# A change to a kernel

A Trainium2 kernel in raw Bass. Each change is traced through the code before it is run; then its result is given, and at the end why.

## The inputs

The reference program's inputs, by name, type and shape:

~~~text
L0_attn_a_x: float32 [16, 512, 128]
L0_attn_a_Wqk: float32 [128, 256]
L0_attn_a_bqk: float32 [256]
L0_attn_a_Wv: float32 [128, 128]
L0_attn_a_bv: float32 [128]
L0_attn_a_Wn: float32 [128, 16]
L0_attn_a_bn: float32 [16]
L0_attn_a_Wo: float32 [128, 128]
L0_attn_a_bo: float32 [128]
L0_attn_b_wq: float32 [128, 128]
L0_attn_b_bq: float32 [128]
L0_attn_b_wk: float32 [128, 128]
L0_attn_b_bk: float32 [128]
L0_attn_b_wv: float32 [128, 128]
L0_attn_b_bv: float32 [128]
L0_attn_b_wo: float32 [128, 128]
L0_attn_b_bo: float32 [128]
L0_ffn_router_w: float32 [128, 16]
L0_ffn_gate_w: float32 [16, 128, 128]
L0_ffn_up_w: float32 [16, 128, 128]
L0_ffn_down_w: float32 [16, 128, 128]
~~~

## The kernel

This version passes the check below. Parts that the changes do not touch are left out, as marked.

~~~python
from contextlib import ExitStack
import concourse.bass as bass
from concourse import mybir
F32 = mybir.dt.float32
BF16 = mybir.dt.bfloat16
I32 = mybir.dt.int32
U32 = mybir.dt.uint32
ALU = mybir.AluOpType
ACT = mybir.ActivationFunctionType
AX = mybir.AxisListType
P = 128
D = 128
H = 16
DH = D // H
GH = 4
NG = H // GH
E = 16
K = 2
B = 16
SEQ = 512
TB = SEQ // P
T = B * SEQ
NT = T // P
# ... lines 24 to 36 left out
TOPU = 6
QG = P // NG
# ... lines 39 to 44 stand in the diff
CALLS = B + 3
LNMAX = -(-K * CAP // UR)
def build(nc, w, out):
    ctx = ExitStack()
    with ctx:
        def sb(name, shape, dt=F32):
            return ctx.enter_context(nc.sbuf_tensor(name, shape, dt))
        def pb(name):
            return ctx.enter_context(nc.psum_tensor(name, [P, 512], F32))
        def sem(name):
            return ctx.enter_context(nc.semaphore(name))
# ... lines 56 to 58 left out
        sent = sb("sent", [P, NT * K])
# ... lines 60 to 70 left out
        a_wo = sb("a_wo", [P, D])
        b_wq = sb("b_wq", [P, D])
# ... lines 73 to 81 stand in the diff
        ones = sb("ones", [P, P])
        zeros = sb("zeros", [P, UT * D])
        onesb = sb("onesb", [P, P], BF16)
        before = sb("before", [P, P], BF16)
        causal = sb("causal", [P, P])
        block8 = sb("block8", [P, P])
        headpos = sb("headpos", [P, H, DH])
        headof = sb("headof", [P, H])
        inturn = sb("inturn", [P, GH])
# ... lines 91 to 110 left out
        xna = sb("xna", [P, TB, D])
        xnT = sb("xnT", [P, SEQ])
        xnf = [sb(f"xnf{h}", [P, TB, D]) for h in range(2)]
        xfT = sb("xfT", [P, SEQ])
# ... lines 115 to 161 left out
        apart = [sb(f"apart{h}", [P, GH, SEQ]) for h in range(2)]
# ... lines 163 to 166 left out
        hid = [sb(f"hid{h}", [P, GT, D]) for h in range(2)]
        hidT = [sb(f"hidT{h}", [P, GT, D]) for h in range(2)]
# ... lines 169 to 175 stand in the diff
        VSTEP = D + DH
        stm = [sb(f"stm{h}", [P, D]) for h in range(2)]
        ctxT = sb("ctxT", [P, SEQ])
        smax = [sb(f"smax{h}", [P, TB, H]) for h in range(2)]
        mT = sb("mT", [H, SEQ])
        m8 = sb("m8", [H, SLOTU])
        m8i = sb("m8i", [H, SLOTU], U32)
        m8f = sb("m8f", [H, SLOTU])
        idg = sb("idg", [H, H, SLOTU])
        idc = sb("idc", [P, 1])
        qsel = sb("qsel", [P, P])
# ... lines 187 to 189 left out
        ainv = sb("ainv", [P, 1])
        cxm = sb("cxm", [P, P])
        cwo = sb("cwo", [P, D])
        pair = [ctx.enter_context(nc.psum_tensor(f"pair{i}", [P, 2, 512], F32)) for i in range(RING)]
        bank = [pb(f"bank{i}") for i in range(2)] + [pair[i // 2][:, i % 2, :] for i in range(2 * RING)]
        names = ("w_in w_in2 vm_zero consts1 consts2 consts3 headof_done kbias_done qbias_done ms0 ms1 wnr x_in0 x_in1 bias_added " + " ".join(f"{k}_{n}" for k in ("att", "ffn") for n in "xn_ready tp_done xT_ready".split()) + " stats moments rs rstd_ready "
                 ""
                 "x1_ready logits_done lmax_done lsub_done lexp_done lsum_done linv_done top_done topi_done topf_done oneh_done "
                 "rank_done rkoh_done rk_done ohnew_done ohsum_done keep_done sbase_done soff_done sval_done sgo_done slots_ready "
                 "w_ready sent0 sent1 counts_done tb table_done tables zeroed stored_all "
# ... lines 200 to 206 stand in the diff
        block = ctx.enter_context(nc.Block())
        def tiles_of(b):
# ... lines 209 to 212 left out
        def settle(eng):
            eng.sem_inc(s["settled"], 1)
        AHEAD = 16
        def each_batch(eng, body):
            body(0, 0, 0, last=False)
            with eng.Fori(0, B // 2 - 2) as i:
# ... lines 219 to 224 stand in the diff
            eng.wait_ge(s["tables"], 2 * layer + 1)
            for e in experts:
                row = eng.value_load(tails[0:1, e:e + 1], min_val=0, max_val=DUMMY - UR)
                eng.dma_start(disp[bass.ds(row, UR), :].rearrange("(p a) d -> p (a d)", a=UT),
                              zeros[:, :]).then_inc(s["zeroed"], 16)
        @block.sync
        def _(sp):
            for h in range(2):
                sp.sem_inc(s[f"y_out{h}"], AHEAD)
            for dst, src in ((a_wq[:, :], w["a_Wqk"][:, 0:D]), (a_wk[:, :], w["a_Wqk"][:, D:2 * D]),
# ... lines 235 to 243 left out
                sp.dma_start(dst, src).then_inc(s["w_in"], 16)
# ... lines 245 to 251 left out
            for dst, src in ((gu_w[:, :, 0:D], w["f_gate"].rearrange("e d h -> d e h")),
                             (gu_w[:, :, D:2 * D], w["f_up"].rearrange("e d h -> d e h")),
                             (dn_w[:, :, :], w["f_down"].rearrange("e d h -> d e h")),
                             (b_wq[:, :], w["b_wqT"]), (b_wk[:, :], w["b_wkT"]),
# ... lines 256 to 263 stand in the diff
                for h in range(2):
                    x_ahead(i, h)
# ... lines 266 to 268 left out
            def experts(layer):
# ... lines 270 to 272 left out
                for h in range(2):
                    sp.wait_ge(s[f"sent{h}"], 16 * TB * K * (B // 2) * (layer + 1))
# ... lines 275 to 310 left out
        def _(pool):
            pool.sem_inc(s["xnf_free"], 2)
# ... lines 313 to 339 left out
            pool.affine_select(out=bv, in_=bv, compare_op=ALU.is_ge, fill=0.0, base=0,
                               pattern=[[-DH, H], [0, DH]], channel_multiplier=1).then_inc(s["ms1"], 1)
# ... lines 342 to 353 left out
            def send(g, i, h):
                pool.wait_ge(s["slots_ready"], g + 1)
                settle(pool)
                for j in range(TB):
                    for k in range(K):
                        pool.indirect_dma_start(
# ... lines 360 to 365 stand in the diff
                pool.wait_ge(s["slg_ready"], g + 1)
                settle(pool)
# ... lines 368 to 375 left out
            def add_bias(b, g, row):
# ... lines 377 to 379 left out
                pool.tensor_tensor(xb, xb, row[:, :].unsqueeze(1).to_broadcast([P, TB, D]), ALU.add).then_inc(s["bias_added"], 1)
            pool.wait_ge(s["w_in"], 16 * 13)
            def masked_v(b, h, c, first=False):
                pool.wait_ge(s["tok_ready"], 2 * b + 2)
                if not first:
                    pool.wait_ge(s["pv_done"], (b - 1) * UA + GH * (c + 1))
                settle(pool)
                dst = vm[:, c, :].rearrange("p (j x) -> p j x", x=VSTEP)[:, :, 0:D].rearrange(
                    "p j (g y) -> p j g y", y=GH * DH)[:, :, :, 0:DH]
                src = toks[h][:, c, D:2 * D].rearrange("p (g j d) -> p j g d", g=NG, j=GH)
                pool.tensor_copy(dst, src).then_inc(s["vm_ready"], 1)
            def attention_a(b, u, h, last=True, next=True, fetch=True):
                if next:
                    for c in range(TB - 1):
                        masked_v(b + 1, 1 - h, c)
# ... lines 395 to 400 stand in the diff
            for c in range(TB):
# ... lines 402 to 408 stand in the diff
            fetch(1, 1)
            fetched(0, 1)
            def selected_rows(b):
# ... lines 412 to 430 stand in the diff
                for h in range(2):
                    fetch(2 * i + h + 1 + B, 1 - h)
                    fetched(i + B // 2, h)
            fetch(2 * B - 1, 1)
# ... lines 435 to 437 left out
        def _(act):
            act.sem_inc(s["hidT_ready"], 1)
            act.wait_ge(s["w_in"], 16 * 13)
            act.activation(a_wnr[:, :].rearrange("p (h d) -> p h d", h=H),
                           a_wn[:, :].unsqueeze(2).to_broadcast([P, H, DH]), ACT.Copy).then_inc(s["wnr"], 1)
            act.activation(cols[:, 2:3], cols[:, 5:6], ACT.Copy, scale=-1.0).then_inc(s["wnr"], 1)
            act.wait_ge(s["wnr"], 2)
# ... lines 445 to 459 stand in the diff
            act.wait_ge(s["kbias_done"], 1)
            def front_a(b, h):
                turned(b, "att", xnT, bank[3])
                act.wait_ge(s["n_done"], b + 1)
                act.activation(einv[:, :], bank[3][:, :], ACT.Exp, bias=cols[:, 2:3], scale=-1.0).then_inc(s["einv_ready"], 1)
                act.wait_ge(s["k_done"], b + 1)
                for j in range(GH):
                    last = act.activation(apart[h][:, j, :], bank[3][:, :], ACT.Identity, bias=kbias[:, j:j + 1],
                                          scale=inturn[:, j:j + 1])
                last.then_inc(s["kT_ready"], 1)
            def context_a(b):
                act.wait_ge(s["pv_done"], b * UA + UA)
                act.activation(ctxT[:, :], bank[1][:, :], ACT.Copy).then_inc(s["ctxT_ready"], 1)
# ... lines 473 to 490 left out
            def experts(layer):
                base = layer * GROUPS
                def xT(g, h):
                    act.wait_ge(s["xe_tp"], g + 1 + base)
                    act.activation(xeT[h][:, :, :].rearrange("p j d -> p (j d)"), bank[0][:, :], ACT.Copy).then_inc(s["xeT_ready"], 1)
# ... lines 496 to 501 left out
                def hT(g, h):
                    act.wait_ge(s["hid_tp"], g + 1 + base)
                    act.activation(hidT[h][:, :, :].rearrange("p j d -> p (j d)"), bank[1][:, :], ACT.Copy).then_inc(s["hidT_ready"], 1)
# ... lines 505 to 519 left out
                silu(GROUPS - 1, 1)
# ... lines 521 to 536 stand in the diff
                               accum_out=asum[:, 0:1]).then_inc(s["aexp_done"], 1)
            def largest(b):
                act.wait_ge(s["mT_done"], b + 1)
                act.activation(mT[:, :], bank[0][0:H, :], ACT.Copy, scale=SCALE).then_inc(s["mTs_done"], 1)
# ... lines 541 to 572 stand in the diff
            apply_norm(B - 1, 2 * B - 1, xnf[1], "ffn", 0, B + 2 + CALLS)
            finish(B - 1)
            experts(1)
        @block.vector
        def _(dve):
            dve.sem_inc(s["y_ready"], 1)
            dve.sem_inc(s["rk_done"], 1)
            dve.wait_ge(s["consts2"], 1)
            dve.tensor_reduce(headof[:, :], headpos[:, :, :], AX.X, ALU.add).then_inc(s["headof_done"], 1)
            dve.wait_ge(s["headof_done"], 1)
            dve.tensor_reduce(inturn[:, :], headof[:, :].rearrange("p (g j) -> p j g", j=GH), AX.X,
                              ALU.add).then_inc(s["consts3"], 1)
            dve.wait_ge(s["consts3"], 1)
            dve.wait_ge(s["w_in"], 16 * 13)
            dve.tensor_scalar(kbias[:, :], inturn[:, :], cols[:, 1:2], None, ALU.mult).then_inc(s["kbias_done"], 1)
# ... lines 588 to 593 left out
            def row_moments(call, W):
                dve.wait_ge(s["stats"], call + 1)
# ... lines 596 to 599 left out
                dve.wait_ge(s["moments"], call + 1)
                dve.tensor_scalar(lnv[:, 0:W], mv[:, 0:W, 1], EPS, None, ALU.add).then_inc(s["rs"], 1)
                dve.tensor_scalar(lnh[:, 0:W], mv[:, 0:W, 1], EPS, -0.5, ALU.add, ALU.mult)
                dve.wait_ge(s["rs"], call * 11 + 1)
                dve.tensor_scalar(lny[0][:, 0:W].bitcast(I32), lnv[:, 0:W].bitcast(I32), -0.5, float(0x5f3759df),
                                  ALU.mult, ALU.add).then_inc(s["rs"], 1)
            def newton(call, W, steps):
                for r in steps:
                    y, z = lny[r % 2], (lny[1 - r % 2] if r < 2 else rstd)
                    dve.wait_ge(s["rs"], call * 11 + 2 + 3 * r)
                    dve.tensor_tensor(lnt[:, 0:W], y[:, 0:W], y[:, 0:W], ALU.mult).then_inc(s["rs"], 1)
                    dve.wait_ge(s["rs"], call * 11 + 3 + 3 * r)
                    dve.tensor_tensor(lnu[:, 0:W], lnt[:, 0:W], lnh[:, 0:W], ALU.mult).then_inc(s["rs"], 1)
                    dve.wait_ge(s["rs"], call * 11 + 4 + 3 * r)
                    dve.scalar_tensor_tensor(out=z[:, 0:W], in0=lnu[:, 0:W], scalar=1.5, in1=y[:, 0:W],
                                             op0=ALU.add, op1=ALU.mult).then_inc(s["rs"], 1)
            def row_shift(call, W):
                dve.wait_ge(s["rs"], call * 11 + 11)
                dve.scalar_tensor_tensor(out=nmr[:, 0:W], in0=mv[:, 0:W, 0], scalar=-1.0, in1=rstd[:, 0:W],
                                         op0=ALU.mult, op1=ALU.mult).then_inc(s["rstd_ready"], 1)
# ... lines 620 to 632 left out
            def route_max(g, at):
                lg = at[:, 0:TB * E].rearrange("p (t e) -> p t e", e=E)
                dve.wait_ge(s["logits_done"], g + 1)
                dve.tensor_reduce(lmax[:, :], lg, AX.X, ALU.max).then_inc(s["lmax_done"], 1)
                dve.wait_ge(s["lmax_done"], g + 1)
                dve.tensor_tensor(lsub[:, :, :], lg, lmax[:, :].unsqueeze(2).to_broadcast([P, TB, E]),
                                  ALU.subtract).then_inc(s["lsub_done"], 1)
            def route_top(g):
                dve.wait_ge(s["lexp_done"], g + 1)
                settle(dve)
                for j in range(TB):
                    last = dve.max(top8[:, j, :], lexp[:, j, :])
                last.then_inc(s["top_done"], 1)
                dve.tensor_reduce(lsum[:, :], lexp[:, :, :], AX.X, ALU.add).then_inc(s["lsum_done"], 1)
                dve.wait_ge(s["top_done"], g + 1)
                settle(dve)
                for j in range(TB):
                    last = dve.max_index(top8i[:, j, :], top8[:, j, :], lexp[:, j, :])
                last.then_inc(s["topi_done"], 1)
                dve.wait_ge(s["lsum_done"], g + 1)
                dve.reciprocal(linv[:, :], lsum[:, :]).then_inc(s["linv_done"], 1)
                dve.wait_ge(s["topi_done"], g + 1)
                dve.tensor_copy(topf[:, :, :], top8i[:, :, 0:K]).then_inc(s["topf_done"], 1)
                dve.wait_ge(s["linv_done"], g + 1)
                dve.tensor_tensor(topw[:, :, :], top8[:, :, 0:K], linv[:, :].unsqueeze(2).to_broadcast([P, TB, K]), ALU.mult)
                dve.wait_ge(s["topf_done"], g + 1)
                for k in range(K):
                    last = dve.tensor_tensor(oneh[:, :, k, :], eiota[:, :].unsqueeze(1).to_broadcast([P, TB, E]),
                                             topf[:, :, k:k + 1].to_broadcast([P, TB, E]), ALU.is_equal)
                last.then_inc(s["oneh_done"], 1)
                dve.wait_ge(s["oneh_done"], g + 1)
                dve.tensor_reduce(ohnew[:, :], oneh[:, :, :, :].rearrange("p t k e -> p (k e) t"), AX.X,
                                  ALU.add).then_inc(s["ohnew_done"], 1)
                dve.tensor_scalar(sbase[:, :, :], topf[:, :, :], float(SPAN), None, ALU.mult).then_inc(s["sbase_done"], 1)
            def route_rows(b, g, h, at):
# ... lines 668 to 673 left out
                dve.tensor_reduce(rank[:, :, :].rearrange("p t k -> p (t k)"), rkoh[:, :, :], AX.X, ALU.add).then_inc(s["rk_done"], 1)
# ... lines 675 to 828 left out
            def add_choice(b, h, k, done):
                for j in range(TB):
                    xb = xs[:, b * TB + j, :]
                    last = dve.scalar_tensor_tensor(out=xb, in0=yg[h][:, K * j + k, :],
                                                    scalar=wts[:, bass.ds((b * TB + j) * K + k, 1)], in1=xb,
                                                    op0=ALU.mult, op1=ALU.add)
# ... lines 835 to 840 left out
                add_choice(b, h, 1, s["combined"])
# ... lines 842 to 859 stand in the diff
                dve.max(m8[:, :], mT[:, :]).then_inc(s["m8_done"], 1)
                dve.wait_ge(s["m8_done"], b + 1)
                settle(dve)
                dve.max_index(m8i[:, :], m8[:, :], mT[:, :]).then_inc(s["m8i_done"], 1)
                dve.wait_ge(s["m8i_done"], b + 1)
                dve.tensor_copy(m8f[:, 0:TOPU], m8i[:, 0:TOPU]).then_inc(s["m8f_done"], 1)
                dve.wait_ge(s["m8f_done"], b + 1)
                dve.tensor_tensor(idg[:, :, :], headrow[:, :, :], m8f[:, :].unsqueeze(1).to_broadcast([H, H, SLOTU]),
                                  ALU.mult).then_inc(s["idg_done"], 1)
            def selections(b):
                dve.wait_ge(s["idx_done"], b + 1)
                dve.tensor_copy(idc[:, :], bank[1][:, P:P + 1]).then_inc(s["idc_done"], 1)
                dve.tensor_tensor(selT[:, :, :], bank[1][:, 0:P].unsqueeze(1).to_broadcast([P, TB, P]),
# ... lines 873 to 880 stand in the diff
                dve.wait_ge(s["amax_done"], b + 1)
                dve.tensor_scalar(aneg[:, :], amax[:, :], -SCALE, None, ALU.mult).then_inc(s["aneg_done"], 1)
            def context(b):
                dve.wait_ge(s["aexp_done"], b + 1)
                dve.reciprocal(ainv[:, :], asum[:, :]).then_inc(s["ainv_done"], 1)
                dve.wait_ge(s["cx_done"], b + 1)
                dve.tensor_tensor(cxm[:, :], bank[1][:, 0:P], block8[:, :], ALU.mult).then_inc(s["cx_ready"], 1)
# ... lines 888 to 938 stand in the diff
            dve.wait_ge(s["combined"], 1)
# ... lines 940 to 950 stand in the diff
            selected_q(b)
# ... lines 952 to 955 left out
            norm(B + 2 + CALLS, b)
            route_max(b + B, bank[1])
            route_top(b + B)
# ... lines 959 to 973 left out
        def _(pe):
            def turn(n, kind, src, dst=bank[0]):
                pe.wait_ge(s[kind + "_xn_ready"], n + 1)
                for j in range(TB):
                    last = pe.transpose(dst[:, j * P:(j + 1) * P], src[:, j, :], ident[:, :])
                last.then_inc(s[kind + "_tp_done"], 1)
            def logits(g, lg):
                pe.wait_ge(s["ffn_xT_ready"], g + 1)
                for j in range(TB):
                    last = pe.matmul(lg[:, j * E:(j + 1) * E], xfT[:, j * P:(j + 1) * P], rt_w[:, :], start=True, stop=True)
                last.then_inc(s["logits_done"], 1)
            def ranks(g, lg):
                pe.wait_ge(s["oneh_done"], g + 1)
                KE = K * E
                rk = lg[:, P:2 * P]
                pe.matmul(rk.rearrange("p (t n) -> p t n", n=KE), onesb[:, :],
                          ohsum[:, :].unsqueeze(1).to_broadcast([P, TB, KE]), start=True, stop=False)
                for j in range(TB - 1):
                    pe.matmul(lg[:, P + (j + 1) * KE:2 * P].rearrange("p (t n) -> p t n", n=KE), onesb[:, :],
                              oneh[:, j, :, :].rearrange("p k e -> p (k e)").unsqueeze(1).to_broadcast([P, TB - 1 - j, KE]),
                              start=False, stop=False)
                pe.matmul(rk, before[:, :], oneh[:, :, :, :].rearrange("p t k e -> p (t k e)"), start=False,
                          stop=True).then_inc(s["rank_done"], 1)
# ... lines 997 to 999 left out
            def project_nq(b, first=False):
                pe.wait_ge(s["att_xT_ready"], b + 1)
                pe.matmul(bank[3][:, :], a_wnr[:, :], xnT[:, :], start=True, stop=True).then_inc(s["n_done"], 1)
                if not first:
                    pe.wait_ge(s["rk_done"], b - 1)
                pe.matmul(bank[0][:, :], a_wq[:, :], xnT[:, :], start=True, stop=True).then_inc(s["q_done"], 1)
            def project_k(b):
                pe.wait_ge(s["einv_ready"], b + 1)
                pe.matmul(bank[3][:, :], a_wk[:, :], xnT[:, :], start=True, stop=True).then_inc(s["k_done"], 1)
# ... lines 1009 to 1018 left out
            def scores_a(b, h, m, first):
# ... lines 1020 to 1022 left out
                for j in range(GH):
                    for q in range(2):
                        at = slice(QG * (g + q), QG * (g + q + 1))
# ... lines 1026 to 1036 left out
            def values(b, h, m):
# ... lines 1038 to 1044 left out
                for j in range(GH):
                    for q in range(2):
                        at = QG * (g + q)
# ... lines 1048 to 1052 left out
            def out_a(b):
                pe.wait_ge(s["ctxT_ready"], b + 1)
                pe.wait_ge(s["rk_done"], b + 1)
# ... lines 1056 to 1099 left out
            ranks(b, bank[0])
# ... lines 1101 to 1105 left out
                    last = pe.matmul(bank[1][0:1, n * UNITS:(n + 1) * UNITS], src[:, 0:1], ident[:, 0:UNITS], start=True, stop=True)
                last.then_inc(s["table_done"], 1)
# ... lines 1108 to 1114 stand in the diff
                        last = pe.transpose(bank[0][:, j * P:(j + 1) * P], xe[r][:, j, :], ident[:, :])
                    last.then_inc(s["xe_tp"], 1)
# ... lines 1117 to 1167 left out
            def project_q(n):
                pe.wait_ge(s["att_xT_ready"], n + B + 1)
                pe.matmul(bank[0][:, :], b_wq[:, :], xnT[:, :], start=True, stop=True).then_inc(s["bproj_done"], 1)
            def project_k(n):
                pe.wait_ge(s["qm_ready"], n + 1)
                pe.matmul(bank[0][:, :], b_wk[:, :], xnT[:, :], start=True, stop=True).then_inc(s["bproj_done"], 1)
            def project_tokens(n, half):
                if half:
                    pe.wait_ge(s["btok_ready"], 2 * n + 1)
                else:
                    pe.wait_ge(s["bkT_ready"], n + 1)
                for j in range(2):
                    t = 2 * half + j
                    last = pe.matmul(bank[0][:, j * 2 * D:(j + 1) * 2 * D], xnT[:, t * P:(t + 1) * P], b_wqv[:, :],
                                     start=True, stop=True)
# ... lines 1183 to 1199 stand in the diff
            def spread_indices(b):
                pe.wait_ge(s["idg_done"], b + 1)
                idr = idg[:, :, :].rearrange("h a u -> h (a u)")
                pe.matmul(bank[1][:, 0:P], ones[0:H, :], idr, start=True, stop=True)
                pe.matmul(bank[1][:, P:P + 1], idr, ones[0:H, 0:1], start=True, stop=True).then_inc(s["idx_done"], 1)
            def select_q(b, h):
                pe.wait_ge(s["sel_done"], b + 1)
                pe.wait_ge(s["btok_ready"], 2 * b + 2)
                for t in range(TB):
                    last = pe.matmul(bank[1][:, 0:P], toks[h][:, t, 0:D], selT[:, t, :], start=(t == 0), stop=(t == TB - 1))
# ... lines 1210 to 1216 stand in the diff
                    last = pe.transpose(bank[1][:, t * P:(t + 1) * P], aexp[:, t * P:(t + 1) * P], ident[:, :])
                last.then_inc(s["aeT_done"], 1)
            def context(b, h):
                pe.wait_ge(s["aeT_ready"], b + 1)
                for t in range(TB):
                    last = pe.matmul(bank[1][:, 0:P], toks[h][:, t, D:2 * D], aexpT[:, t * P:(t + 1) * P], start=(t == 0), stop=(t == TB - 1))
                last.then_inc(s["cx_done"], 1)
            def context_out(b):
                pe.wait_ge(s["cx_ready"], b + 1)
                pe.matmul(bank[1][:, 0:D], cxm[:, :], b_wo[:, :], start=True, stop=True).then_inc(s["cw_done"], 1)
            def scatter_context(b):
                pe.wait_ge(s["selrow_done"], b + 1)
                pe.wait_ge(s["cw_ready"], b + 1)
# ... lines 1230 to 1281 stand in the diff
            turn_exp(b)
            context(b, 1)
            context_out(b)
            scatter_context(b)
            turn(b + B, "ffn", xnf[1])
            logits(b + B, bank[1])
            ranks(b + B, bank[1])
# ... lines 1289 to 1310 left out
~~~

## The check

Each version is built for the chip and then run in the instruction-level simulator with its race detector on. The run must end, and the outputs must be finite and agree with the reference within bounds. A version can fail by a data race, a semaphore race, a deadlock, NaN or inf, wrong values, a read of memory that it has not written, or a refusal by the build. The simulator fills memory that was never written with NaN and refuses most reads of bytes that still belong to an earlier tile.

## Change 1, to the kernel above

~~~diff
--- before.py
+++ after.py
@@ -39,6 +39,8 @@
 UA = TB * NG
 RING = 3
 PAIRS = TB * H // 2
+HALF = SEQ // 2
+LOWEST = -3.0e38
 SLOTU = 8
 EPS = 1e-5
 SCALE = float(DH) ** -0.5
@@ -73,9 +75,8 @@
         b_wk = sb("b_wk", [P, D])
         b_wqv = sb("b_wqv", [P, 2 * D])
         b_wo = sb("b_wo", [P, D])
-        cols = sb("cols", [P, 6])
+        cols = sb("cols", [P, 7])
         a_kvb = sb("a_kvb", [P, 2 * D])
-        b_qvb = sb("b_qvb", [P, 2 * D])
         a_bo = sb("a_bo", [P, D])
         b_bo = sb("b_bo", [P, D])
         ident = sb("ident", [P, P])
@@ -169,7 +170,10 @@
         ye = [sb(f"ye{h}", [P, GT, D]) for h in range(2)]
         einv = sb("einv", [P, SEQ])
         qTs = [sb(f"qT{h}", [P, SEQ]) for h in range(2)]
-        kTs = [sb(f"kT{h}", [P, SEQ]) for h in range(2)]
+        kTs = [sb(f"kT{h}", [P, SEQ + HALF]) for h in range(2)]
+        rel = [sb(f"rel{n}", [P, 2, HALF]) for n in range(RING)]
+        voutb = sb("voutb", [P, D])
+        vbias = sb("vbias", [P, P])
         pT = [sb(f"pT{n}", [P, GH, P]) for n in range(4)]
         selT, sel, aexp, aexpT = pT[0], *(t[:, :, :].rearrange("p a b -> p (a b)") for t in pT[1:])
         toks = [sb(f"tok{h}", [P, TB, 2 * D]) for h in range(2)]
@@ -200,7 +204,7 @@
                  "xe_in0 xe_in1 xe_tp xeT_ready gu_done silu_done hid_done hid_tp hidT_ready y_done y_ready xe_in2 xe_in3 y_out0 y_out1 "
                  "slg_ready got0 got1 comb0 combined "
                  "n_done q_done k_done kv_done einv_ready qT_ready kT_ready tok_ready vm_ready pv_done sc_done pT_ready state_done stm_ready ctxT_ready o_done "
-                 "bproj_done tokproj_done btok_ready qm_ready bkT_ready selrow_done bsc_done bmax_done mT_done mTs_done m8_done m8i_done m8f_done idg_done "
+                 "bproj_done tokproj_done btok_ready qm_ready bkT_ready selrow_done bsc_done relu_done bmax_done kdiff_done vbias_done vout_done voutb_done mT_done mTs_done m8_done m8i_done m8f_done idg_done "
                  "idx_done idc_done sel_done qsel_done qsel_ready att_done amax_done aneg_done aexp_done aeT_done aeT_ready cx_done cx_ready "
                  "cw_done ainv_done cw_ready bo_done x_out settled xnf_free fetched")
         s = {n: sem(n) for n in names.split()}
@@ -219,6 +223,14 @@
                 body(2 * i + 1, i, 1)
                 body(2 * i + 2, i + 1, 0)
             body(B - 3, B // 2 - 2, 1)
+            body(B - 2, B // 2 - 1, 0, fetch=False)
+            body(B - 1, B // 2 - 1, 1, next=False, fetch=False)
+        def each_batch_b(eng, body):
+            body(0, 0, 0, last=False, before=False)
+            body(1, 0, 1, before=False)
+            with eng.Fori(0, B // 2 - 2) as i:
+                body(2 * i + 2, i + 1, 0)
+                body(2 * i + 3, i + 1, 1)
             body(B - 2, B // 2 - 1, 0, fetch=False)
             body(B - 1, B // 2 - 1, 1, next=False, fetch=False)
         def clear_tails(eng, layer, experts):
@@ -256,8 +268,7 @@
                              (b_wqv[:, 0:D], w["b_wqT"]), (b_wqv[:, D:2 * D], w["b_wvT"]), (b_wo[:, :], w["b_woT"]),
                              (cols[:, 3:4], w["b_bq"].rearrange("(p a) -> p a", a=1)),
                              (cols[:, 4:5], w["b_bk"].rearrange("(p a) -> p a", a=1)),
-                             (b_qvb[:, 0:D], w["b_bq"].rearrange("(a n) -> a n", a=1).to_broadcast([P, D])),
-                             (b_qvb[:, D:2 * D], w["b_bv"].rearrange("(a n) -> a n", a=1).to_broadcast([P, D])),
+                             (cols[:, 6:7], w["b_bv"].rearrange("(p a) -> p a", a=1)),
                              (b_bo[:, :], w["b_bo"].rearrange("(a n) -> a n", a=1).to_broadcast([P, D]))):
                 sp.dma_start(dst, src).then_inc(s["w_in2"], 16)
             with sp.Fori(1, B // 2 - 1) as i:
@@ -360,6 +371,7 @@
                             out=disp, out_offset=bass.IndirectOffsetOnAxis(ap=sli[h][:, K * j + k:K * j + k + 1], axis=0),
                             in_=xnf[h][:, j, :], in_offset=None, bounds_check=DUMMY - 1, oob_is_err=False,
                         ).then_inc(s[f"sent{h}"], 16)
+            def sent(i, h):
                 pool.wait_ge(s[f"sent{h}"], (i + 1) * 16 * TB * K)
                 pool.sem_inc(s["xnf_free"], 1)
             def fetch(g, h):
@@ -395,6 +407,7 @@
                 add_bias(b, b, a_bo)
                 if last:
                     send(b - 1, u + h - 1, 1 - h)
+                    sent(u + h - 1, 1 - h)
                 if next:
                     masked_v(b + 1, 1 - h, TB - 1)
             pool.wait_ge(s["vm_zero"], 1)
@@ -402,7 +415,8 @@
                 masked_v(0, 0, c, True)
             each_batch(pool, attention_a)
             send(B - 1, B // 2 - 1, 1)
-            pool.wait_ge(s["w_in2"], 16 * 13)
+            sent(B // 2 - 1, 1)
+            pool.wait_ge(s["w_in2"], 16 * 12)
             pool.wait_ge(s["stored_all"], 1)
             fetch(0, 0)
             fetched(0, 0)
@@ -412,19 +426,31 @@
                 pool.wait_ge(s["idc_done"], b + 1)
                 settle(pool)
                 pool.tensor_scalar(sel[:, :], tokrow[:, :], idc[:, 0:1], None, ALU.is_equal).then_inc(s["selrow_done"], 1)
-            def body(b, u, h, last=True, next=True, fetch_=True):
+            def key_differences(n, k):
+                pool.wait_ge(s["bkT_ready"], n + 1)
+                settle(pool)
+                pool.tensor_tensor(kTs[k][:, SEQ:], kTs[k][:, 0:HALF], kTs[k][:, HALF:SEQ], ALU.subtract).then_inc(s["kdiff_done"], 1)
+            def body(b, u, h, last=True, next=True, fetch_=True, before=True):
                 if fetch_:
                     fetch(b + 2, h)
+                if before:
+                    send(b - 2 + B, u - 1 + B // 2, h)
                 if last:
                     selected_rows(b - 1)
                 if fetch_:
                     fetched(u + 1, h)
                 add_bias(b, b + B, b_bo)
-                if last:
-                    send(b - 1 + B, u + h - 1 + B // 2, 1 - h)
-            each_batch(pool, lambda b, u, h, last=True, next=True, fetch=True: body(b, u, h, last, next, fetch))
+                if next:
+                    key_differences(b + 1, 1 - h)
+                if before:
+                    sent(u - 1 + B // 2, h)
+            key_differences(0, 0)
+            each_batch_b(pool, lambda b, u, h, last=True, next=True, fetch=True, before=True: body(b, u, h, last, next, fetch, before))
+            send(2 * B - 2, B - 1, 0)
+            sent(B - 1, 0)
             selected_rows(B - 1)
             send(2 * B - 1, B - 1, 1)
+            sent(B - 1, 1)
             pool.wait_ge(s["stored_all"], 2)
             fetch(B, 0)
             with pool.Fori(0, B // 2 - 1) as i:
@@ -445,15 +471,17 @@
             def turned(n, kind, dst, src=bank[0]):
                 act.wait_ge(s[kind + "_tp_done"], n + 1)
                 act.activation(dst[:, :], src[:, :], ACT.Copy).then_inc(s[kind + "_xT_ready"], 1)
-            def apply_norm(b, n, dst, kind, q, call):
-                act.wait_ge(s["rstd_ready"], call + 1)
-                if kind == "ffn":
-                    act.wait_ge(s["xnf_free"], n + 1)
-                for j in range(TB):
+            def apply_norm(b, n, dst, kind, q, call, tiles=range(TB)):
+                if 0 in tiles:
+                    act.wait_ge(s["rstd_ready"], call + 1)
+                    if kind == "ffn":
+                        act.wait_ge(s["xnf_free"], n + 1)
+                for j in tiles:
                     at = q * TB + j
                     last = act.activation(dst[:, j, :], xs[:, b * TB + j, :], ACT.Identity, bias=nmr[:, at:at + 1],
                                           scale=rstd[:, at:at + 1])
-                last.then_inc(s[kind + "_xn_ready"], 1)
+                if TB - 1 in tiles:
+                    last.then_inc(s[kind + "_xn_ready"], 1)
             def route_exp(g):
                 act.wait_ge(s["lsub_done"], g + 1)
                 act.activation(lexp[:, :, :], lsub[:, :, :], ACT.Exp).then_inc(s["lexp_done"], 1)
@@ -521,16 +549,18 @@
                 hT(GROUPS - 2, 0)
                 hT(GROUPS - 1, 1)
             experts(0)
-            act.wait_ge(s["w_in2"], 16 * 13)
-            def masked_q(n, k):
-                act.wait_ge(s["bproj_done"], 2 * n + 1)
-                for j in range(GH):
+            act.wait_ge(s["w_in2"], 16 * 12)
+            def masked_q(n, k, turns=range(GH)):
+                if 0 in turns:
+                    act.wait_ge(s["bproj_done"], 2 * n + 1)
+                for j in turns:
                     last = act.activation(apart[k][:, j, :], bank[0][:, :], ACT.Identity, bias=qbias[:, j:j + 1],
                                           scale=inturn[:, j:j + 1])
-                last.then_inc(s["qm_ready"], 1)
+                if GH - 1 in turns:
+                    last.then_inc(s["qm_ready"], 1)
             def keys(n, k):
                 act.wait_ge(s["bproj_done"], 2 * n + 2)
-                act.activation(kTs[k][:, :], bank[0][:, :], ACT.Identity, bias=cols[:, 4:5]).then_inc(s["bkT_ready"], 1)
+                act.activation(kTs[k][:, 0:SEQ], bank[0][:, :], ACT.Identity, bias=cols[:, 4:5]).then_inc(s["bkT_ready"], 1)
             def selected_exp(b):
                 act.wait_ge(s["aneg_done"], b + 1)
                 act.activation(aexp[:, :], bank[1][:, :], ACT.Exp, bias=aneg[:, 0:1], scale=SCALE,
@@ -541,32 +571,55 @@
             def turned_exp(b):
                 act.wait_ge(s["aeT_done"], b + 1)
                 act.activation(aexpT[:, :], bank[1][:, :], ACT.Copy).then_inc(s["aeT_ready"], 1)
+            def queries_values(n, k, half):
+                act.wait_ge(s["tokproj_done"], 2 * n + half + 1)
+                act.activation(toks[k][:, 2 * half:2 * half + 2, :].rearrange("p t n -> p (t n)"), bank[0][:, :],
+                               ACT.Copy).then_inc(s["btok_ready"], 1)
+            def first_half_above(b, n):
+                act.wait_ge(s["bsc_done"], b * PAIRS + n + 1)
+                act.activation(rel[n % RING][:, :, :], pair[n % RING][:, :, HALF:SEQ], ACT.Relu).then_inc(s["relu_done"], 1)
+            def body(b, u, h, last=True, next=True, fetch=True, before=True):
+                for n in range(PAIRS):
+                    first_half_above(b, n)
+                    if before and n == 0:
+                        turned(b - 2 + B, "ffn", xfT)
+                    if before and n == 2:
+                        route_exp(b - 2 + B)
+                    if last and n == 3:
+                        largest(b - 1)
+                    if next and n == 6:
+                        turned(b + 1 + B, "att", xnT)
+                    if next and n in (9, 10):
+                        masked_q(b + 1, 1 - h, range(2 * (n - 9), 2 * (n - 8)))
+                    if next and n == 13:
+                        keys(b + 1, 1 - h)
+                    if last and n == 15:
+                        selected_exp(b - 1)
+                    if last and n == 17:
+                        turned_exp(b - 1)
+                    if next and n == 18:
+                        queries_values(b + 1, 1 - h, 0)
+                    if next and n == 21:
+                        queries_values(b + 1, 1 - h, 1)
+                    if last and n in (29, 30):
+                        apply_norm(b - 1, b - 1 + B, xnf[1 - h], "ffn", 0, b + 2 + CALLS, range(2 * (n - 29), 2 * (n - 28)))
+                    if fetch and n in (30, 31):
+                        apply_norm(b + 2, b + 2 + B, xna, "att", int(last), b + 2 + CALLS, range(2 * (n - 30), 2 * (n - 29)))
             def finish(b):
                 turned(b + B, "ffn", xfT)
                 route_exp(b + B)
-            def body(b, u, h, last=True, next=True, fetch=True):
-                if last:
-                    largest(b - 1)
-                if next:
-                    turned(b + 1 + B, "att", xnT)
-                    masked_q(b + 1, 1 - h)
-                    keys(b + 1, 1 - h)
-                if last:
-                    selected_exp(b - 1)
-                    turned_exp(b - 1)
-                if last:
-                    apply_norm(b - 1, b - 1 + B, xnf[1 - h], "ffn", 0, b + 2 + CALLS)
-                if fetch:
-                    apply_norm(b + 2, b + 2 + B, xna, "att", int(last), b + 2 + CALLS)
-                if last:
-                    finish(b - 1)
             apply_norm(0, B, xna, "att", 0, CALLS)
             act.wait_ge(s["qbias_done"], 1)
+            act.wait_ge(s["vout_done"], 1)
+            act.activation(voutb[:, :], bank[1][:, 0:D], ACT.Copy).then_inc(s["voutb_done"], 1)
             turned(B, "att", xnT)
             masked_q(0, 0)
             keys(0, 0)
+            for half in range(2):
+                queries_values(0, 0, half)
             apply_norm(1, B + 1, xna, "att", 0, CALLS + 1)
-            each_batch(act, body)
+            each_batch_b(act, body)
+            finish(B - 2)
             largest(B - 1)
             selected_exp(B - 1)
             turned_exp(B - 1)
@@ -842,18 +895,19 @@
             tables(0)
             experts(0)
             dve.wait_ge(s["w_ready"], B)
-            dve.wait_ge(s["w_in2"], 16 * 13)
+            dve.wait_ge(s["w_in2"], 16 * 12)
             dve.tensor_scalar(qbias[:, :], inturn[:, :], cols[:, 3:4], None, ALU.mult).then_inc(s["qbias_done"], 1)
+            dve.tensor_scalar(vbias[:, :], block8[:, :], cols[:, 6:7], None, ALU.mult).then_inc(s["vbias_done"], 1)
             indices(0, 0)
-            def q_and_v(b, h, half):
-                dve.wait_ge(s["tokproj_done"], 2 * b + half + 1)
-                dve.tensor_tensor(toks[h][:, 2 * half:2 * half + 2, :], bank[0][:, :].rearrange("p (t n) -> p t n", t=2),
-                                  b_qvb[:, :].unsqueeze(1).to_broadcast([P, 2, 2 * D]), ALU.add).then_inc(s["btok_ready"], 1)
             def largest(b, h, n):
-                dve.wait_ge(s["bsc_done"], b * PAIRS + n + 1)
+                dve.wait_ge(s["relu_done"], b * PAIRS + n + 1)
+                settle(dve)
                 t, j, a = n // (H // 2), n % (H // 2) // 2, n % 2
-                two = smax[h][:, t, :].rearrange("p (a q j) -> p a q j", a=2, q=2)[:, a, :, j]
-                dve.tensor_reduce(two, pair[n % RING][:, :, :], AX.X, ALU.max).then_inc(s["bmax_done"], 1)
+                for q in range(2):
+                    head = (2 * a + q) * GH + j
+                    dve.tensor_tensor_reduce(out=rel[n % RING][:, q, :], in0=pair[n % RING][:, q, 0:HALF], in1=rel[n % RING][:, q, :],
+                                             scale=1.0, scalar=LOWEST, op0=ALU.add, op1=ALU.max,
+                                             accum_out=smax[h][:, t, head:head + 1]).then_inc(s["bmax_done"], 1)
             def top_queries(b):
                 dve.wait_ge(s["mTs_done"], b + 1)
                 settle(dve)
@@ -873,8 +927,10 @@
                                   tokcol[:, :].unsqueeze(2).to_broadcast([P, TB, P]), ALU.is_equal).then_inc(s["sel_done"], 1)
             def selected_q(b):
                 dve.wait_ge(s["qsel_done"], b + 1)
-                dve.tensor_tensor(qsel[:, :].rearrange("p (h u) -> p h u", h=H), bank[1][:, 0:P].rearrange("p (h u) -> p h u", h=H),
-                                  headof[:, :].unsqueeze(2).to_broadcast([P, H, SLOTU]), ALU.mult).then_inc(s["qsel_ready"], 1)
+                dve.scalar_tensor_tensor(out=qsel[:, :].rearrange("p (h u) -> p h u", h=H),
+                                         in0=bank[1][:, 0:P].rearrange("p (h u) -> p h u", h=H), scalar=cols[:, 3:4],
+                                         in1=headof[:, :].unsqueeze(2).to_broadcast([P, H, SLOTU]), op0=ALU.add,
+                                         op1=ALU.mult).then_inc(s["qsel_ready"], 1)
             def selected_max(b):
                 dve.wait_ge(s["att_done"], b + 1)
                 dve.tensor_reduce(amax[:, :], bank[1][:, :], AX.X, ALU.max).then_inc(s["amax_done"], 1)
@@ -888,51 +944,48 @@
             def context_out(b):
                 dve.wait_ge(s["cw_done"], b + 1)
                 dve.wait_ge(s["ainv_done"], b + 1)
-                dve.tensor_scalar(cwo[:, :], bank[1][:, 0:D], ainv[:, 0:1], None, ALU.mult).then_inc(s["cw_ready"], 1)
+                dve.scalar_tensor_tensor(out=cwo[:, :], in0=bank[1][:, 0:D], scalar=ainv[:, 0:1], in1=voutb[:, :],
+                                         op0=ALU.mult, op1=ALU.add).then_inc(s["cw_ready"], 1)
             def residual(b):
                 dve.wait_ge(s["bias_added"], b + B + 1)
                 dve.wait_ge(s["bo_done"], b + 1)
                 xb = xs[:, tiles_of(b), :]
                 dve.tensor_tensor(xb, xb, bank[1][:, :].rearrange("p (t d) -> p t d", t=TB), ALU.add).then_inc(s["x1_ready"], 1)
                 dve.wait_ge(s["x1_ready"], b + B + 1)
-            def body(b, u, h, last=True, next=True, fetch=True):
+            def body(b, u, h, last=True, next=True, fetch=True, before=True):
                 for n in range(PAIRS):
                     largest(b, h, n)
                     if fetch and n == 0:
                         indices(b + 2, h)
-                    if last and n == 2:
+                    if before and n == 1:
+                        route_max(b - 2 + B, bank[1])
+                    if before and n == 3:
+                        route_top(b - 2 + B)
+                    if last and n == 4:
                         top_queries(b - 1)
-                    if last and n == 4:
+                    if before and n == 6:
+                        route_rows(b - 2, b - 2 + B, h, bank[1])
+                    if last and n == 8:
                         selections(b - 1)
-                    if last and n == 7:
+                    if last and n == 10:
                         selected_q(b - 1)
-                    if last and n == 10:
+                    if last and n == 13:
                         selected_max(b - 1)
-                    if last and n == 14:
+                    if last and n == 18:
                         context(b - 1)
-                    if next and n == 15:
-                        q_and_v(b + 1, 1 - h, 0)
-                    if last and n == 17:
+                    if last and n == 21:
                         context_out(b - 1)
-                    if fetch and n == 18:
+                    if fetch and n == 22:
                         add_first(b + 2, h, b + 2)
-                    if next and n == 18:
-                        q_and_v(b + 1, 1 - h, 1)
-                    if fetch and n == 19:
+                    if fetch and n == 23:
                         add_second(b + 2, h, b + 2)
-                    if last and n == 20:
+                    if last and n == 24:
                         residual(b - 1)
-                    if fetch and n == 20:
+                    if fetch and n == 24:
                         dve.wait_ge(s["combined"], b + 3)
-                    if 20 <= n < 24:
+                    if 24 <= n < 28:
                         norm(b + 2 + CALLS, *([b - 1] if last else []), *([b + 2] if fetch else []),
-                             parts=((0,), (1,), (2,), (3, 4))[n - 20])
-                    if last and n == 27:
-                        route_max(b - 1 + B, bank[1])
-                    if last and n == 28:
-                        route_top(b - 1 + B)
-                    if last and n == 31:
-                        route_rows(b - 1, b - 1 + B, 1 - h, bank[1])
+                             parts=((0,), (1,), (2,), (3, 4))[n - 24])
             indices(1, 1)
             add_first(0, 0, 0)
             add_second(0, 0, 0)
@@ -940,11 +993,14 @@
             norm(CALLS, 0)
             add_first(1, 1, 1)
             add_second(1, 1, 1)
-            for half in range(2):
-                q_and_v(0, 0, half)
+            dve.wait_ge(s["voutb_done"], 1)
             dve.wait_ge(s["combined"], 2)
             norm(CALLS + 1, 1)
-            each_batch(dve, body)
+            each_batch_b(dve, body)
+            b = B - 2
+            route_max(b + B, bank[1])
+            route_top(b + B)
+            route_rows(b, b + B, 0, bank[1])
             b = B - 1
             top_queries(b)
             selections(b)
@@ -1108,7 +1164,7 @@
             def experts(layer):
                 base = layer * GROUPS
                 pe.wait_ge(s["tables"], 2 * (layer + 1))
-                pe.wait_ge(s["w_in2"], 16 * 13)
+                pe.wait_ge(s["w_in2"], 16 * 12)
                 def turn_x(g, r, i):
                     pe.wait_ge(s[f"xe_in{r}"], (i + 1 + layer * (GROUPS // NX)) * 16 * GU)
                     for j in range(GT):
@@ -1183,17 +1239,17 @@
                 last.then_inc(s["tokproj_done"], 1)
             def scores(b, h, n, first):
                 t, j, a = n // (H // 2), n % (H // 2) // 2, n % 2
-                if n >= RING:
-                    pe.wait_ge(s["bmax_done"], b * PAIRS + n - RING + 1)
-                elif not first:
-                    pe.wait_ge(s["bmax_done"], b * PAIRS - (PAIRS - 1 - n) % RING)
                 for q in range(2):
+                    if n >= RING:
+                        pe.wait_ge(s["bmax_done"], 2 * (b * PAIRS + n - RING) + q + 1)
+                    elif not first:
+                        pe.wait_ge(s["bmax_done"], 2 * (b * PAIRS - (PAIRS - 1 - n) % RING) + q - 1)
                     at = slice(QG * (2 * a + q), QG * (2 * a + q + 1))
-                    last = pe.matmul(pair[n % RING][:, q, :], apart[h][at, j, t * P:(t + 1) * P], kTs[h][at, :],
+                    last = pe.matmul(pair[n % RING][:, q, :], apart[h][at, j, t * P:(t + 1) * P], kTs[h][at, HALF:],
                                      start=True, stop=True)
                 last.then_inc(s["bsc_done"], 1)
             def turn_largest(b, h):
-                pe.wait_ge(s["bmax_done"], b * PAIRS + PAIRS)
+                pe.wait_ge(s["bmax_done"], 2 * (b * PAIRS + PAIRS))
                 for t in range(TB):
                     last = pe.transpose(bank[0][0:H, t * P:(t + 1) * P], smax[h][:, t, :], ident[:, :])
                 last.then_inc(s["mT_done"], 1)
@@ -1210,7 +1266,7 @@
                 last.then_inc(s["qsel_done"], 1)
             def selected_scores(b, h):
                 pe.wait_ge(s["qsel_ready"], b + 1)
-                pe.matmul(bank[1][:, :], qsel[:, :], kTs[h][:, :], start=True, stop=True).then_inc(s["att_done"], 1)
+                pe.matmul(bank[1][:, :], qsel[:, :], kTs[h][:, 0:SEQ], start=True, stop=True).then_inc(s["att_done"], 1)
             def turn_exp(b):
                 pe.wait_ge(s["aexp_done"], b + 1)
                 for t in range(TB):
@@ -1230,52 +1286,62 @@
                 for t in range(TB):
                     last = pe.matmul(bank[1][:, t * D:(t + 1) * D], sel[:, t * P:(t + 1) * P], cwo[:, :], start=True, stop=True)
                 last.then_inc(s["bo_done"], 1)
-            def body(b, u, h, last=True, next=True, fetch=True):
+            def body(b, u, h, last=True, next=True, fetch=True, before=True):
                 pe.wait_ge(s["bkT_ready"], b + 1)
+                pe.wait_ge(s["kdiff_done"], b + 1)
                 for n in range(PAIRS):
                     scores(b, h, n, not last)
-                    if last and n == 1:
+                    if before and n == 0:
+                        turn(b - 2 + B, "ffn", xnf[h])
+                    if before and n == 1:
+                        logits(b - 2 + B, bank[1])
+                    if last and n == 3:
                         turn_largest(b - 1, 1 - h)
-                    if last and n == 4:
-                        spread_indices(b - 1)
-                    if next and n == 5:
+                    if before and n == 6:
+                        ranks(b - 2 + B, bank[1])
+                    if next and n == 6:
                         if last:
                             pe.wait_ge(s["mTs_done"], b)
                         turn(b + 1 + B, "att", xna)
-                    if last and n == 7:
+                    if last and n == 8:
+                        if before:
+                            pe.wait_ge(s["rk_done"], b + B)
+                        spread_indices(b - 1)
+                    if next and n == 9:
+                        project_q(b + 1)
+                    if last and n == 10:
                         select_q(b - 1, 1 - h)
-                    if next and n == 8:
-                        project_q(b + 1)
-                    if last and n == 9:
-                        selected_scores(b - 1, 1 - h)
-                    if next and n == 10:
+                    if next and n == 12:
                         project_k(b + 1)
                     if last and n == 13:
+                        selected_scores(b - 1, 1 - h)
+                    if last and n == 16:
                         turn_exp(b - 1)
-                    if last and n == 14:
+                    if next and n == 17:
+                        project_tokens(b + 1, 0)
+                    if last and n == 18:
                         context(b - 1, 1 - h)
-                    if next and n == 15:
-                        project_tokens(b + 1, 0)
-                    if last and n == 17:
+                    if next and n == 20:
+                        project_tokens(b + 1, 1)
+                    if last and n == 21:
                         context_out(b - 1)
-                    if next and n == 18:
-                        project_tokens(b + 1, 1)
-                    if last and n == 20:
+                    if last and n == 24:
                         scatter_context(b - 1)
-                    if last and n == 26:
-                        turn(b - 1 + B, "ffn", xnf[1 - h])
-                    if last and n == 27:
-                        logits(b - 1 + B, bank[1])
-                    if last and n == 31:
-                        ranks(b - 1 + B, bank[1])
+            pe.wait_ge(s["vbias_done"], 1)
+            pe.matmul(bank[1][:, 0:D], vbias[:, :], b_wo[:, :], start=True, stop=True).then_inc(s["vout_done"], 1)
             turn(B, "att", xna)
             project_q(0)
             project_k(0)
             for half in range(2):
                 project_tokens(0, half)
-            each_batch(pe, body)
+            each_batch_b(pe, body)
+            b = B - 2
+            turn(b + B, "ffn", xnf[0])
+            logits(b + B, bank[1])
+            ranks(b + B, bank[1])
             b = B - 1
             turn_largest(b, 1)
+            pe.wait_ge(s["rk_done"], 2 * B)
             spread_indices(b)
             select_q(b, 1)
             selected_scores(b, 1)
~~~

### Trace

1. Hunks in order.
- Constants `HALF` = 256 and `LOWEST`.
- `cols` grows to 7 columns, and `b_qvb` goes.
- `kTs[h]` becomes [P, 768]. `rel` (3 × [P,2,256]), `voutb` and `vbias` are new.
- New semaphores: `relu_done`, `kdiff_done`, `vbias_done`, `vout_done`, `voutb_done`.
- `each_batch_b` peels bodies 0 and 1 with `before=False`.
- Loads: two `b_qvb` loads go, one `cols[:, 6:7]` load comes, and `w_in2` waits become 16*12.
- Pool: `send` is split from `sent`, and `key_differences` is added.
- ACT: `apply_norm` and `masked_q` are sliced. `queries_values` and `first_half_above` are new, and the body is interleaved by n.
- DVE: `largest` uses `tensor_tensor_reduce`, with `bmax_done` twice per pair. Slots move, `selected_q` adds the q bias, and `context_out` adds `voutb`.
- PE: `scores` reads `kTs[h][at, HALF:]`, with waits per q. `selected_scores` reads 0:SEQ, slots move, and `vbias` is multiplied by `b_wo`.

2. The load count: the old constant is 13. Two starts leave and one joins, so 12 increments of 16, which agrees with 16*12 in Pool, ACT, DVE and PE. `cols[:, 6:7]` is read by DVE after that wait.

3. Does the maximum still mean the same? `kTs[at, HALF:]` is columns 256..767: the upper keys, then lower minus upper. Hence `pair[..., 0:HALF]` holds q·k_hi and `pair[..., HALF:SEQ]` holds q·(k_lo − k_hi). Relu of the latter plus the former is max(lo, hi), and the running max starts at -3.0e38. The head index (2a+q)*4+j matches the old `(a q j)` view. One input is PSUM and one SBUF, within the PSUM page's limit of one PSUM tensor input for VectorE.

4. The ring waits. PAIRS = 32, RING = 3. For n = 3, q = 0 the wait is 2*(32b+0)+1, the first half of pair 0. For n = 0 at b = 1: 2*(32−1)+q−1 = 61+q. Pair 30 in batch 0 gives counts 61 and 62, and 30 % 3 = 0, so this is right. For n = 1: 2*32+q−1 = 63+q, pair 31, right. `turn_largest(b-1)` waits 64b, all of the previous batch.

5. Could ACT's write of `rel[n % 3]` overtake DVE's read of pair n−3? ACT waits `bsc_done` for n, whose matmuls waited for `bmax_done` of n−3, both halves. DVE in turn waits `relu_done`, so ACT and DVE do not meet in the pair's banks. This closes.

6. Bank 0, middle trip. PE order: ffn turn at n=0, largest at 3, att turn at 6, project_q 9, project_k 12, tokens 17 and 20. `logits` at n=1 waits `ffn_xT_ready`, so ACT's copy is over before `turn_largest`. The att turn follows `mTs_done` ≥ b. project_q waits `att_xT_ready`, project_k waits `qm_ready`, tokens wait `bkT_ready` and then `btok_ready`. Each evacuation precedes the next write. For b = 1 without `before`, `turn_largest(0)` follows `bmax_done` 64, which follows ACT's n=31, hence its last `queries_values` at n=21.

7. Bank 1 and routing. `spread_indices(b-1)` waits `rk_done` ≥ b+B. One initial increment, B from layer 0 and b−1 from routed batches 0..b−2 give exactly b+B, so the wait is met by `route_rows(b-2)` at DVE n=6. PE has already issued scores 8 by then, so DVE is not starved.

8. `xnf_free` for `apply_norm(b-1, ...)` needs b−1+B+1 = b+B. The count is 2 + B + (number of layer-1 `sent`), so b−2 of them suffice. Pool's body b−1 has made the one for batch b−3 by then. No cycle appears.

9. Who still reads `kTs[1-h]` when the next keys arrive? In body b, ACT at n=13 runs `keys(b + 1, 1 - h)`, writing `kTs[k][:, 0:SEQ]`. Batch b−1 has the same parity as b+1, so the buffer holds batch b−1's keys, and PE's `selected_scores(b - 1, 1 - h)` reads `kTs[h][:, 0:SEQ]` of that very buffer. Before the change PE ran it at n=9 and `project_k(b + 1)` at n=10. The wait `bproj_done` ≥ 2n+2 in `keys` therefore followed the read, since matmuls complete in program order (the Trainium skill, TensorE page). Now `project_k` is at n=12 and `selected_scores` at n=13, in the reverse order.

10. Run with b=1, h=1 (`last` and `next` both true). PE: ..., scores 12, `project_k(2)`, scores 13, `selected_scores(0, 0)` reading `kTs[0]`. ACT: `first_half_above(1, 13)` waits `bsc_done` ≥ 32+14 = 46, from scores 13. Then `keys(2, 0)` waits `bproj_done` ≥ 6, from `project_k(2)`. Both increments come from instructions ahead of `selected_scores`. Does another ACT wait imply `att_done`? The earlier ones are `mT_done` in `largest` (n=3), `att_tp_done` (n=6), and `bproj_done` in `masked_q` (n=9). `selected_exp`, which depends on `att_done` through DVE, comes at n=15, after the write. In the other direction, `selected_scores` waits only `qsel_ready`, from DVE, and nothing makes it wait or precede `keys`. The read and the write of `kTs[0][:, 0:512]` are unordered.

11. The same question for `toks[1-h]`. ACT at n=18 runs `queries_values(b + 1, 1 - h, 0)`, writing tiles 0 and 1, all 2*D columns. Its waits are `bsc_done` of scores 18 and `tokproj_done` from `project_tokens(b + 1, 0)` at PE n=17. PE at n=18, after scores 18, runs `context(b - 1, 1 - h)`, which reads `toks[h][:, t, D:2 * D]` for t = 0..3. Formerly context was at 14 and project_tokens at 15. Now the producer's matmul precedes the read, so ACT's write has no edge to it either. `select_q` at n=10 stays ahead of 17 and is safe. The second half at n=21 follows project_tokens at n=20, after context, and is safe.

12. Other neighbours, briefly. `apart[1-h]` is written at n=9 and 10, and its last readers were batch b−1's scores, complete in PE order before project_q. `key_differences` writes columns 512.. after `bkT_ready`, and their last readers are those same scores. `xna` is rewritten at n=30, long after the turn at n=6. `voutb` is written before `voutb_done`, on which DVE waits before batch processing.

13. Weighing. The arithmetic, counts, ring and bank order hold. Two buffer reuses lost their order: `kTs[1-h]` between `keys(b+1)` and `selected_scores(b-1)`, and `toks[1-h]` between `queries_values(b+1, ., 0)` and `context(b-1)`. Both are missing on every schedule from body 1, and the `kTs` one comes first. Wrong values could follow, but a race detector should report the unordered pair first. The forecast is a data race on `kTs[0]` in batch 1 of the second layer.

Verdict before the run: it fails with a data race (chance of passing: 4 in 100).

### Result

The version failed with a data race.

~~~text
RaceCondition: Single-core race (core 0)
WRITE(kT0) without proper synchronization with prior op READ(kT0) which is PE instruction #3365, but this WRITE is only synchronized with PE instructions through #3364.
Prior Instruction I-10354 :  PE Matmult wait:S[qsel_ready]>=1 out=[dt.float32@bank1_set:[[512, 128], [1, 512]]] in=[dt.float32@kT0_set:[[768, 128], [1, 512]], dt.float32@qsel_set:[[128, 128], [1, 128]]] start_tensor_calc=True stop_tensor_calc=True tile_size=(128, 128) tile_position=(0, 0)  update:S[att_done]++1
Current Instruction I-2921 : ACT Activation wait:S[bproj_done]>=6 out=[dt.float32@kT0_set:[[768, 128], [1, 512]]] in=[dt.float32@bank0_set:[[512, 128], [1, 512]], dt.float32@cols_set+4:[[7, 128], [1, 1]], 1, 0] func=ActivationFunctionType.Identity  update:S[bkT_ready]++1
~~~

## Trying a fix

Steps 9 and 10 found it: #3365 is the `kT0` read updating `att_done`, and ACT's `bproj_done` >= 6 reaches only #3364. Step 11 found the twin on `toks`. Each projection must follow the old reader on PE; its existing semaphore then orders ACT's write.

~~~diff
--- before.py
+++ after.py
@@ -1312,14 +1312,14 @@
                     if last and n == 10:
                         select_q(b - 1, 1 - h)
-                    if next and n == 12:
-                        project_k(b + 1)
                     if last and n == 13:
                         selected_scores(b - 1, 1 - h)
+                    if next and n == 13:
+                        project_k(b + 1)
                     if last and n == 16:
                         turn_exp(b - 1)
-                    if next and n == 17:
-                        project_tokens(b + 1, 0)
                     if last and n == 18:
                         context(b - 1, 1 - h)
+                    if next and n == 18:
+                        project_tokens(b + 1, 0)
                     if next and n == 20:
                         project_tokens(b + 1, 1)
~~~

`bproj_done` and the first `tokproj_done` now cover the old readers, with all counts and the bank 0 order unchanged. The new risk is a deadlock: `project_k` now stands behind `qsel_ready` (DVE n=10), and the token projection behind `aeT_ready` (ACT n=17). Both come before ACT's waits at n=13 and n=18, so no cycle forms. A fault hidden by the first race, or wrong values from the new arithmetic, remains possible but less likely. Chance of passing: 85 in 100.

The patched version passed the check.

The patched version passed, without running on a chip. It cures the fault; no run tested either move alone. It gives up the change's issue of both projections ahead of the old reads. "ACT's `bproj_done` >= 6 reaches only #3364" is false: it reaches `project_k(2)`, while `bsc_done` from scores 13 reaches #3364. "Each projection must follow the old reader" is too strong: ACT waits on `att_done` and `cx_done` are another place.

## Why change 1 failed

Two rules of the Trainium skill decide: engines run in parallel and synchronize only through semaphores (The Big Picture page), and matmuls complete in program order (TensorE page). In the passing kernel `selected_scores` at n = 9 preceded `project_k` at n = 10, and `context` at 14 preceded `project_tokens` at 15, so the projection's semaphore covered each read. A chip could score batch 0 against batch 2's keys; not run.

The trace in hindsight. Step 9 decided it, and step 10 fixed the instance. Recounted and true: the loads, 13 to 12; the ring waits 61+q and 63+q; the `rk_done` sum b+B; the `xnf_free` need of b−2.

Step 11's second fault is real in the printed lines, though the failing run stopped earlier and did not show it. The patched version lacks it: `project_tokens(b + 1, 0)` is at n = 18, behind `context(b - 1, 1 - h)`, and ACT's copy at n = 18 waits for that projection.

To carry over. When the slots of an in-order engine's stream are reshuffled, check for each reused tile that a wait of the overwriting engine still covers the last read of the old contents. That wait must count, directly or through another engine, the read itself or an instruction that completes after it.
